# A change to a kernel

A Trainium2 kernel in raw Bass. Each change is traced through the code before it is run; then its result is given, and at the end why.

## The inputs

From the reference program:

~~~python
kernel_name = 'mk_cond_seq_d2_seqx_r4_b43e31'
~~~

The reference program's inputs, by name, type and shape:

~~~text
x: float32 [32, 256, 256]
cond_1024: float32 [32, 256]
L0_cond_w_norm1: float32 [256]
L0_cond_t1_w1: float32 [256, 256]
L0_cond_t1_b1: float32 [256]
L0_cond_t1_w2: float32 [256, 512]
L0_cond_t1_b2: float32 [512]
L0_cond_w_norm2: float32 [256]
L0_cond_t2_w1: float32 [256, 256]
L0_cond_t2_b1: float32 [256]
L0_cond_t2_w2: float32 [256, 512]
L0_cond_t2_b2: float32 [512]
L0_cond_wq: float32 [256, 256]
L0_cond_bq: float32 [256]
L0_cond_wk: float32 [256, 256]
L0_cond_bk: float32 [256]
L0_cond_wv: float32 [256, 256]
L0_cond_bv: float32 [256]
L0_cond_wo: float32 [256, 256]
L0_cond_bo: float32 [256]
L0_cond_w_gate: float32 [256, 1024]
L0_cond_w_up: float32 [256, 1024]
L0_cond_w_down: float32 [1024, 256]
L1_cond_ln_g: float32 [256]
L1_cond_ln_b: float32 [256]
L1_cond_Wg: float32 [256, 256]
L1_cond_bg: float32 [256]
L1_cond_Wb: float32 [256, 256]
L1_cond_bb: float32 [256]
L1_cond_Wqkv: float32 [768, 256]
L1_cond_bqkv: float32 [768]
L1_cond_Wp: float32 [256, 256]
L1_cond_bp: float32 [256]
L1_cond_W1: float32 [1024, 256]
L1_cond_b1: float32 [1024]
L1_cond_W2: float32 [256, 1024]
L1_cond_b2: float32 [256]
~~~

## The kernel

This version passes the check below. Parts that the changes do not touch are left out, as marked.

~~~python
from contextlib import ExitStack
import numpy as np
import concourse.bass as bass
from concourse import mybir
ALU = mybir.AluOpType
ACT = mybir.ActivationFunctionType
AX_X = mybir.AxisListType.X
F32 = mybir.dt.float32
F32R = mybir.dt.float32r
P = 128
B = 32
S = 256
D = 256
H = 16
HD = D // H
FF = 1024
KT = D // P
TT = S // P
FT = FF // P
PAIRS = FT // 2
# ... lines 21 to 23 left out
WCOLS = KT * 1024
EPS = 1e-5
RING = 3
FIRST_LOOPED, LAST_LOOPED = 3, 30
# ... lines 28 to 50 left out
class Events:
    def __init__(self, sem, layer):
# ... lines 53 to 55 left out
        self.gs_loaded = sem(f"gs_loaded{layer}")
        self.stack0 = sem(f"stack0{layer}")
# ... lines 58 to 64 stand in the diff
        self.exped = sem(f"exped{layer}")
        self.pv_made = sem(f"pv_made{layer}")
        self.o_taken = sem(f"o_taken{layer}")
        self.o_turned = sem(f"o_turned{layer}")
        self.o_normed = sem(f"o_normed{layer}")
        self.a_turned = sem(f"a_turned{layer}")
        self.a_high = sem(f"a_high{layer}")
        self.a_low = sem(f"a_low{layer}")
        self.out_made = sem(f"out_made{layer}")
        self.res_added = sem(f"res_added{layer}")
        self.msA = sem(f"msA{layer}")
        self.rstdA = sem(f"rstdA{layer}")
        self.scaledA = sem(f"scaledA{layer}")
        self.turnedA = sem(f"turnedA{layer}")
        self.affineA = sem(f"affineA{layer}")
        self.highA = sem(f"highA{layer}")
        self.lowA = sem(f"lowA{layer}")
        self.msB = sem(f"msB{layer}")
        self.rstdB = sem(f"rstdB{layer}")
        self.scaledB = sem(f"scaledB{layer}")
        self.turnedB = sem(f"turnedB{layer}")
        self.affineB = sem(f"affineB{layer}")
        self.highB = sem(f"highB{layer}")
        self.lowB = sem(f"lowB{layer}")
        self.qk_made = sem(f"qk_made{layer}")
        self.qk_biased = sem(f"qk_biased{layer}")
        self.coss = sem(f"coss{layer}")
        self.sins = sem(f"sins{layer}")
        self.roped = sem(f"roped{layer}")
        self.qk_high = sem(f"qk_high{layer}")
        self.qk_low = sem(f"qk_low{layer}")
        self.v_made = sem(f"v_made{layer}")
        self.v_taken = sem(f"v_taken{layer}")
        self.m_turned = sem(f"m_turned{layer}")
        self.m_taken = sem(f"m_taken{layer}")
        self.gate_made = sem(f"gate_made{layer}")
        self.up_made = sem(f"up_made{layer}")
        self.gelued = sem(f"gelued{layer}")
        self.multed = sem(f"multed{layer}")
# ... lines 104 to 110 stand in the diff
        self.finished = sem(f"finished{layer}")
        self.link = sem(f"link{layer}")
def build_program(nc, x, w_all, w_small, vecs, condT, rows, tables, out):
    mid = nc.dram_tensor("mid", (B, S, D), F32, kind="Internal").ap()
    gs_rows = nc.dram_tensor("gs_rows", (B, 2 * D), F32, kind="Internal").ap()
    with ExitStack() as ctx:
        def sb(name, shape, dt=F32):
            return ctx.enter_context(nc.sbuf_tensor(name, shape, dt))
        def sem(name):
            return ctx.enter_context(nc.semaphore(name))
        wh = [sb(f"wh{c}", [P, WCOLS], F32R) for c in range(4)]
        wl = [sb(f"wl{c}", [P, WCOLS], F32R) for c in range(4)]
# ... lines 123 to 129 left out
        hid_h = sb("hid_h", [P, FT, S], F32R)
        hid_l = sb("hid_l", [P, FT, S], F32R)
        probs = sb("probs", [P, 2, TT, 4, S])
        val = sb("val", [P, RING, TT, H, HD + 1])
        rope = sb("rope", [P, 2, S])
        x_in = sb("x_in", [P, TT, D])
        x_res = sb("x_res", [P, TT, D])
        x_mid = sb("x_mid", [P, TT, D])
        x_ffn = sb("x_ffn", [P, TT, D])
        xn = sb("xn", [P, TT, D])
        nf = sb("nf", [P, KT, S])
        nah, nal = sb("nah", [P, KT, S], F32R), sb("nal", [P, KT, S], F32R)
        nbh, nbl = sb("nbh", [P, KT, S], F32R), sb("nbl", [P, KT, S], F32R)
        qk = sb("qk", [P, KT, 2, S])
        qk_sw = sb("qk_sw", [P, 2, S])
        qk_hl = sb("qk_hl", [P, KT, 4, S], F32R)
        gated = sb("gated", [P, 2, 2, S])
        oT = sb("oT", [P, 4, S])
# ... lines 148 to 154 left out
        attn = xn
        xnA = [x_in, qk_sw]
# ... lines 157 to 164 left out
        mxT = sb("mxT", [8, 2, S], F32R)
        st6 = [sb("st6a", [P, TT, 6]), sb("st6b", [P, TT, 6])]
        mv = [sb("mva", [P, TT, 2]), sb("mvb", [P, TT, 2])]
        ms = [sb("msa", [P, TT]), sb("msb", [P, TT])]
        rstd = [sb("rstda", [P, TT]), sb("rstdb", [P, TT])]
        mhalf = sb("mhalf", [P, TT])
        zero = sb("zero", [P, TT])
# ... lines 172 to 177 stand in the diff
        vectors_in = sem("vectors_in")
        staged = [sem(f"chunk{c}_in") for c in range(4)]
# ... lines 180 to 195 left out
        ev = [Events(sem, 0), Events(sem, 1)]
        def at(b):
            return slice(b, b + 1) if isinstance(b, int) else bass.ds(b, 1)
        def act_of(b):
            return not isinstance(b, int) or 0 <= b < B
        def wait(eng, s, b, per, c):
            if isinstance(b, int):
                if b >= B:
                    b, c = B - 1, per
                if b * per + c > 0:
                    eng.wait_ge(s, b * per + c)
            elif per == 1:
                eng.wait_ge(s, b + c)
            else:
# ... lines 210 to 227 stand in the diff
            uses = USES[L]
            u = [x[0] for x in uses].index(name)
            return d_bank[(m * len(uses) + u) % 3]
        def wait_dense(eng, L, i, name):
            uses = USES[L]
            n = len(uses)
            u = [x[0] for x in uses].index(name)
            for back in range(1, 2 * n):
                k = u - 3 * back
                it, slot = k // n, k % n
# ... lines 238 to 244 stand in the diff
                wait(eng, s, b, per, c)
                return
# ... lines 247 to 253 stand in the diff
                    step(r + j, (FIRST_LOOPED + j) % RING)
            for i in range(LAST_LOOPED, last_iteration(L) + 1):
                step(i, i % RING)
        block = ctx.enter_context(nc.Block())
# ... lines 258 to 269 stand in the diff
            pe.wait_ge(consts, 3)
            pe.wait_ge(vectors_in, 16 * 5)
            for net in range(2):
                for m in range(KT):
                    for k in range(KT):
                        last = mm(bank[0][:, (net * 2 + m) * B:(net * 2 + m + 1) * B],
# ... lines 276 to 306 left out
            for L in range(2):
                n = ev[L]
                ah, al = wh[0], wl[0]
# ... lines 310 to 348 left out
                def o_turn(i, m, b, tt):
                    o = dense(L, i, m, f"o{tt}")
                    wait(pe, n.o_taken, b, 4, 4)
                    wait_dense(pe, L, i, f"o{tt}")
                    for g in range(4):
                        last = turn(o[:, g * P:(g + 1) * P], oT[:, g, tt * P:(tt + 1) * P])
                    last.then_inc(n.o_turned, 1)
                def x_turn(i, m, b, name, src, ready, per, made):
# ... lines 357 to 363 left out
                def project_qk(i, m, b, t):
# ... lines 365 to 374 left out
                def project_v(i, m, b):
# ... lines 376 to 382 left out
                def project_out(i, m, b):
# ... lines 384 to 387 left out
                    for tt in range(TT):
# ... lines 389 to 391 left out
                        last = mm(o[:, tt * D:(tt + 1) * D], ones_r[:, :], obias[:, L, :], start=False, stop=True,
                                  skip_group_check=True)
                    last.then_inc(n.out_made, 1)
                def max_turn(i, m, b, half):
# ... lines 396 to 402 left out
                def ffn_in(i, m, b, name, w_h, w_l, p, made):
                    o = dense(L, i, m, name)
                    if name == "G0":
                        wait(pe, n.highB, b, 1, 1)
                        wait(pe, n.lowB, b, 1, 1)
                    wait_dense(pe, L, i, name)
                    for f in range(2):
                        c = (2 * p + f) * P
# ... lines 411 to 427 stand in the diff
                        if act_of(i):
                            scores(i, r_s, h)
                        if act_of(i - 1):
# ... lines 431 to 469 stand in the diff
            V = nc.vector
# ... lines 471 to 534 left out
            for L in range(2):
# ... lines 536 to 550 left out
                def stats(b, which, src, made):
# ... lines 552 to 570 left out
                def scale_x(b, which, src, dst, ready, done):
# ... lines 572 to 579 left out
                def halves(b, hi, lo, ready, high, low, used):
                    wait(dve, ready, b, 2, 2)
                    used()
                    V.tensor_copy(hi[:, :, :], nf[:, :, :]).then_inc(high, 1)
                    wait(dve, high, b, 1, 1)
                    V.tensor_tensor(lo[:, :, :], nf[:, :, :], hi[:, :, :].bitcast(F32), ALU.subtract).then_inc(low, 1)
                def norm_o(i, m, b, tt):
# ... lines 587 to 598 left out
                def attn_low(i, m, b):
                    o = dense(L, i, m, "oT")
                    wait(dve, n.a_high, b, 1, 1)
                    wait(dve, n.out_made, b - 1, 1, 1)
                    V.tensor_tensor(atl[:, :, :], o[:, :].rearrange("p (t n) -> p t n", t=KT), ath[:, :, :].bitcast(F32),
                                    ALU.subtract).then_inc(n.a_low, 1)
                def add_res(i, m, b):
# ... lines 606 to 608 left out
                    if L == 0:
                        wait(dve, n.ffn_copied, b - 1, 1, 1)
                    else:
                        wait(dve, n.shifted, b - 1, 1, 1)
                    V.tensor_tensor(x_mid[:, :, :], o[:, :].rearrange("p (t n) -> p t n", t=TT), x_res[:, :, :],
                                    ALU.add).then_inc(n.res_added, 1)
# ... lines 615 to 637 stand in the diff
                    wait(dve, n.up_made, b, 4, p + 1)
                    V.tensor_tensor(gated[:, p % 2, :, :], gated[:, p % 2, :, :], o[:, :].rearrange("p (t n) -> p t n", t=2),
                                    ALU.mult).then_inc(n.multed, 1)
                def hid_lower(b, p):
                    wait(dve, n.h_high, b, 4, p + 1)
                    V.tensor_tensor(hid_l[:, 2 * p:2 * p + 2, :], gated[:, p % 2, :, :], hid_h[:, 2 * p:2 * p + 2, :].bitcast(F32),
                                    ALU.subtract).then_inc(n.h_low, 1)
                def scale_row(b):
                    wait(dve, n.scaledB, b, 2, 2)
                    wait(dve, n.gs_loaded, b, 16, 16)
# ... lines 648 to 706 stand in the diff
            A = nc.scalar.activation
# ... lines 708 to 719 left out
            for L in range(2):
# ... lines 721 to 733 left out
                def affine(i, m, b, name, which, made, done, free):
                    o = dense(L, i, m, name)
                    wait(act, made, b, 1, 1)
                    free()
                    for t in range(KT):
                        A(nf[:, t, :], o[:, t * S:(t + 1) * S], ACT.Identity, scale=mod[:, which, t, at(b)],
                          bias=mod[:, which + 1, t, at(b)]).then_inc(done, 1)
                def attn_high(i, m, b):
                    o = dense(L, i, m, "oT")
                    wait(act, n.a_turned, b, 1, 1)
                    wait(act, n.out_made, b - 1, 1, 1)
                    A(ath[:, :, :], o[:, :].rearrange("p (t n) -> p t n", t=KT), ACT.Copy).then_inc(n.a_high, 1)
# ... lines 746 to 756 stand in the diff
                          bias=vec[:, c:c + 1]).then_inc(n.qk_biased, 1)
                def qk_higher(b, t):
                    if L == 0:
                        wait(act, n.roped, b, 2, t + 1)
                    else:
                        wait(act, n.qk_biased, b, 4, 2 * t + 2)
                    wait(act, n.stack0 if t == 0 else n.stack1, b - 1, 96, 96)
                    A(qk_hl[:, t, 1:3, :], qk[:, t, :, :], ACT.Copy).then_inc(n.qk_high, 1)
                def take_m(i, m, b, half):
                    o = dense(L, i, m, "m" + "AB"[half])
                    wait(act, n.m_turned, b, 2, half + 1)
                    wait(act, n.rows0 if half == 0 else n.rows1, b - 1, 32, 32)
                    A(mxT[:, half, :], o[0:8, 0:S], ACT.Copy).then_inc(n.m_taken, 1)
                def take_v(i, m, b, r):
                    o = dense(L, i, m, "V")
                    wait(act, n.v_made, b, 1, 1)
                    wait(act, n.pv_made, b - RING, 4, 4)
                    A(val[:, r, :, :, 0:HD], o[:, :].rearrange("p (t h c) -> p t h c", t=TT, h=H),
                      ACT.Copy).then_inc(n.v_taken, 1)
                def gelu(i, m, b, p):
# ... lines 777 to 832 stand in the diff
            G = nc.gpsimd
            G.memset(ident[:, :], 0.0).then_inc(consts, 1)
            pool.wait_ge(consts, 2)
            G.affine_select(out=ident[:, :], in_=ident[:, :], compare_op=ALU.not_equal, fill=1.0, base=0,
                            pattern=[[-1, P]], channel_multiplier=1).then_inc(consts, 1)
            pool.wait_ge(presets, 2)
            for L in range(2):
                n = ev[L]
                def root(b, which, made, done, used, per):
                    wait(pool, made, b, 6, 6)
                    wait(pool, used, b - 1, per, per)
                    G.tensor_tensor(rstd[which][:, :], ms[which][:, :], mhalf[:, :], ALU.pow).then_inc(done, 1)
# ... lines 845 to 854 stand in the diff
                            wait(pool, n.gs_loaded, i - 2, 16, 16)
                            wait(pool, n.scaledB, i - 2, 2, 2)
                            wait(pool, n.stored, i - 3, 16, 16)
                            G.tensor_tensor(x_outs[1], x_mid[:, :, :], gs[:, 1:2, :].broadcast_to([P, TT, D]),
                                            ALU.add).then_inc(n.shifted, 1)
                            wait(pool, n.shifted, i - 2, 1, 1)
                            wait(pool, n.scaled_row, i - 2, 1, 1)
                            G.tensor_tensor(x_outs[1], x_outs[1], x_ffn[:, :, :], ALU.add).then_inc(n.finished, 1)
                    if L == 0:
# ... lines 864 to 869 stand in the diff
                            G.tensor_tensor(x_ffn[:, :, :], x_mid[:, :, :], zero[:, :].unsqueeze(2).broadcast_to([P, TT, D]),
                                            ALU.add).then_inc(n.ffn_copied, 1)
                run(pool, L, step)
        @block.sync
        def _(sp):
            for dst, src in ((vec[:, :], vecs), (cond[:, :, :], condT), (small[:, :, :], w_small), (bo_row, rows),
                             (rope[:, :, :], tables)):
                sp.dma_start(dst, src).then_inc(vectors_in, 16)
# ... lines 878 to 883 left out
            for L in range(2):
# ... lines 885 to 889 left out
                def load_x(b):
                    wait(sp, n.turnedA if L == 0 else n.scaledA, b - 1, 1 if L == 0 else 2, 1 if L == 0 else 2)
                    sp.dma_start(x_in[:, :, :], tokens(src, b)).then_inc(n.x_loaded, 16)
                def load_res(b):
                    wait(sp, n.res_added, b - 1, 1, 1)
                    sp.dma_start(x_res[:, :, :], tokens(src, b)).then_inc(n.res_loaded, 16)
                def load_gs(b):
                    wait(sp, n.finished, b - 1, 1, 1)
                    sp.dma_start(gs.rearrange("p a n -> p (a n)"),
                                 gs_rows[at(b), :].partition_broadcast(P)).then_inc(n.gs_loaded, 16)
# ... lines 900 to 907 stand in the diff
                    for par in range(2):
                        for piece, js in enumerate((slice(1, 3), slice(1, 4, 2), slice(0, 3, 2))):
                            p0 = 64 * par + HD * piece
                            sp.dma_start(stack[p0:p0 + HD, r, HALF * t:HALF * (t + 1), :, :].bitcast(F32),
                                         qk_hl[64 * par:64 * par + 64, t, js, :].bitcast(F32))\
                              .then_inc(n.stack0 if t == 0 else n.stack1, 16)
                def max_rows(b, r, half):
                    wait(sp, n.m_taken, b, 2, half + 1)
                    for par in range(2):
                        p0 = 64 * par + ROWS
                        sp.dma_start(stack[p0:p0 + 1, r, HALF * half:HALF * (half + 1), 0, :].bitcast(F32),
# ... lines 919 to 959 stand in the diff
                    for r in range(RING):
                        for par in range(2):
# ... lines 962 to 972 stand in the diff
def kernel(**inputs):
# ... lines 974 to 983 left out
    q1, k1, v1 = (qkv[:, :, j].reshape(D, D).T for j in range(3))
# ... lines 985 to 1021 left out
~~~

## The check

Each version is built for the chip and then run in the instruction-level simulator with its race detector on. The run must end, and the outputs must be finite and agree with the reference within bounds. A version can fail by a data race, a semaphore race, a deadlock, NaN or inf, wrong values, a read of memory that it has not written, or a refusal by the build. The simulator fills memory that was never written with NaN and refuses most reads of bytes that still belong to an earlier tile. The race detector takes semaphore waits and drains, with what follows from them, as order. Queue order serves between TensorE's matmuls and transposes, except in the row-tile case below; on another engine it does not order a compute instruction's write after an earlier compute instruction's read, whatever the distance. It also counts as data races, when nothing orders them, two engines on one PSUM bank and 32-partition quadrant, reads included; two matmuls from different row tiles of one tiling mode into one bank and quadrant; and two Pool instructions in which different Q7 cores both read or both write the same 16 partitions, the cores being counted from each operand's start partition. A wait on an engine's compute instruction covers its earlier compute instructions. Most reads of SBUF or PSUM bytes last written under another tensor's name are refused, padding included.

## Change 1, to the kernel above

~~~diff
--- before.py
+++ after.py
@@ -58,7 +58,7 @@
         self.stack1 = sem(f"stack1{layer}")
         self.rows0 = sem(f"rows0{layer}")
         self.rows1 = sem(f"rows1{layer}")
-        self.swapped = sem(f"swapped{layer}")
+        self.swapped = (sem(f"swapped0{layer}"), sem(f"swapped1{layer}"))
         self.s_made = sem(f"s_made{layer}")
         self.maxed = sem(f"maxed{layer}")
         self.t_made = sem(f"t_made{layer}")
@@ -104,7 +104,8 @@
         self.h_high = sem(f"h_high{layer}")
         self.h_low = sem(f"h_low{layer}")
         self.down_made = sem(f"down_made{layer}")
-        self.ffn_added = sem(f"ffn_added{layer}")
+        self.ffn_added0 = sem(f"ffn_added0{layer}")
+        self.ffn_added1 = sem(f"ffn_added1{layer}")
         self.ffn_copied = sem(f"ffn_copied{layer}")
         self.shifted = sem(f"shifted{layer}")
         self.scaled_row = sem(f"scaled_row{layer}")
@@ -172,6 +173,7 @@
         turn_mark = sb("turn_mark", [P, 1])
         rc = sb("rc", [P, TT, H])
         x_outs = [x_ffn, gated[:, 1]]
+        swaps = [qk_sw[:, :, :], gated[:, 1]]
         gs = gated[:, 0]
         bank = [ctx.enter_context(nc.psum_tensor(f"bank{k}", [P, 512], F32)) for k in range(8)]
         s_bank, t_bank, o_bank, d_bank = bank[0:2], bank[2:4], bank[4], bank[5:8]
@@ -210,18 +212,19 @@
                 eng.wait_ge(s, b * per + c)
         def ring_uses(L):
             n = ev[L]
-            uses = [("o0", -2, n.o_normed, 2, 1), ("o1", -2, n.o_normed, 2, 2), ("TA", 1, n.affineA, 2, 2),
-                    ("oT", -2, n.a_low, 1, 1), ("q0", 1, n.qk_biased, 4, 2), ("out", -2, n.res_added, 1, 1),
-                    ("q1", 1, n.qk_biased, 4, 4)]
             if L == 0:
-                uses += [("TB", -2, n.affineB, 2, 2), ("dn", -3, n.ffn_added, 1, 1)]
-            uses += [("mA", 0, n.m_taken, 2, 1), ("V", 1, n.v_taken, 1, 1)]
-            if L == 0:
-                uses += [("G0", -2, n.gelued, 4, 1), ("U0", -2, n.multed, 4, 1)]
-            uses += [("mB", 0, n.m_taken, 2, 2)]
-            if L == 0:
-                for p in range(1, PAIRS):
-                    uses += [(f"G{p}", -2, n.gelued, 4, p + 1), (f"U{p}", -2, n.multed, 4, p + 1)]
+                uses = [("out", -2, n.res_added, 1, 1), ("d0", -3, n.ffn_added0, 1, 1), ("q0", 1, n.qk_biased, 4, 2),
+                        ("q1", 1, n.qk_biased, 4, 4), ("TB", -2, n.affineB, 2, 2), ("d1", -3, n.ffn_added1, 1, 1),
+                        ("mA", 0, n.m_taken, 2, 1), ("V", 1, n.v_taken, 1, 1), ("TA", 2, n.affineA, 2, 2),
+                        ("G0", -2, n.gelued, 4, 1), ("U0", -2, n.multed, 4, 1), ("mB", 0, n.m_taken, 2, 2),
+                        ("G1", -2, n.gelued, 4, 2), ("U1", -2, n.multed, 4, 2), ("o0", -1, n.o_normed, 2, 1),
+                        ("o1", -1, n.o_normed, 2, 2), ("G2", -2, n.gelued, 4, 3), ("U2", -2, n.multed, 4, 3),
+                        ("oT", -1, n.a_low, 1, 1), ("G3", -2, n.gelued, 4, 4), ("U3", -2, n.multed, 4, 4)]
+            else:
+                uses = [("q0", 1, n.qk_biased, 4, 2), ("o0", -2, n.o_normed, 2, 1), ("o1", -2, n.o_normed, 2, 2),
+                        ("q1", 1, n.qk_biased, 4, 4), ("oT", -2, n.a_low, 1, 1), ("V", 1, n.v_taken, 1, 1),
+                        ("out", -2, n.res_added, 1, 1), ("mA", 0, n.m_taken, 2, 1), ("TA", 2, n.affineA, 2, 2),
+                        ("mB", 0, n.m_taken, 2, 2)]
             return uses
         USES = [ring_uses(0), ring_uses(1)]
         def dense(L, i, m, name):
@@ -238,7 +241,7 @@
                 _, off, s, per, c = uses[slot]
                 b = i + it + off
                 if isinstance(i, int):
-                    if i + it < -1:
+                    if i + it < -2:
                         return
                     if not act_of(b):
                         continue
@@ -247,7 +250,7 @@
         def last_iteration(L):
             return 34 if L == 0 else 33
         def run(eng, L, step):
-            for i in range(-1, FIRST_LOOPED):
+            for i in range(-2, FIRST_LOOPED):
                 step(i, i % RING)
             with eng.Fori(FIRST_LOOPED, LAST_LOOPED - RING + 1, RING) as r:
                 for j in range(RING):
@@ -258,12 +261,12 @@
         @block.tensor
         def _(pe):
             mm = nc.tensor.matmul
-            def exact(o, pairs, start=True):
+            def exact(o, pairs, start=True, stop=True):
                 n = len(pairs)
                 for k, ((ah, al), (bh, bl)) in enumerate(pairs):
                     mm(o, ah, bh, start=start and k == 0, stop=False, skip_group_check=True)
                     mm(o, al, bh, start=False, stop=False, skip_group_check=True)
-                    last = mm(o, ah, bl, start=False, stop=k == n - 1, skip_group_check=True)
+                    last = mm(o, ah, bl, start=False, stop=stop and k == n - 1, skip_group_check=True)
                 return last
             def turn(o, a):
                 return mm(o, a, ident[:, :], start=True, stop=True, is_transpose=True)
@@ -411,17 +414,55 @@
                         last = exact(o[:, f * S:(f + 1) * S], [((w(w_h, k, c, c + P), w(w_l, k, c, c + P)),
                                                                (nbh[:, k, :], nbl[:, k, :])) for k in range(KT)])
                     last.then_inc(made, 1)
-                def ffn_out(i, m, b):
-                    o = dense(L, i, m, "dn")
-                    wait(pe, n.h_low, b, 4, 4)
-                    wait(pe, n.h_high, b, 4, 4)
-                    wait_dense(pe, L, i, "dn")
-                    for tt in range(TT):
-                        c = slice(tt * P, (tt + 1) * P)
-                        last = exact(o[:, tt * D:(tt + 1) * D], [((hid_h[:, k, c], hid_l[:, k, c]),
-                                                                 (wh[3][:, k * D:(k + 1) * D], wl[3][:, k * D:(k + 1) * D]))
-                                                                for k in range(FT)])
-                    last.then_inc(n.down_made, 1)
+                def ffn_out(i, m, b, tt, part):
+                    o = dense(L, i, m, f"d{tt}")
+                    if tt == 0 and part == 0:
+                        wait(pe, n.h_low, b, 4, 4)
+                        wait(pe, n.h_high, b, 4, 4)
+                    if part == 0:
+                        wait_dense(pe, L, i, f"d{tt}")
+                    c = slice(tt * P, (tt + 1) * P)
+                    for k in range(part * FT // 2, (part + 1) * FT // 2):
+                        last = exact(o[:, 0:D], [((hid_h[:, k, c], hid_l[:, k, c]),
+                                                  (wh[3][:, k * D:(k + 1) * D], wl[3][:, k * D:(k + 1) * D]))],
+                                     start=k == 0, stop=k == FT - 1)
+                    if part == 1:
+                        last.then_inc(n.down_made, 1)
+                def ffn_pair(i, m, p):
+                    if act_of(i - 2):
+                        ffn_in(i, m, i - 2, f"G{p}", wh[1], wl[1], p, n.gate_made)
+                        ffn_in(i, m, i - 2, f"U{p}", wh[2], wl[2], p, n.up_made)
+                def dense_work(i, m, h):
+                    if L == 0:
+                        if h == 0 and act_of(i - 2):
+                            project_out(i, m, i - 2)
+                        if h in (1, 3, 6, 8) and act_of(i - 3):
+                            ffn_out(i, m, i - 3, h // 6, h in (3, 8))
+                        if h in (2, 4) and act_of(i + 1):
+                            project_qk(i, m, i + 1, h // 4)
+                        if h == 5 and act_of(i - 2):
+                            x_turn(i, m, i - 2, "TB", xn, n.scaledB, TT, n.turnedB)
+                        if h == 9 and act_of(i):
+                            max_turn(i, m, i, 0)
+                        if h == 10 and act_of(i + 1):
+                            project_v(i, m, i + 1)
+                        if h == 13 and act_of(i + 2):
+                            x_turn(i, m, i + 2, "TA", xnA[L], n.scaledA, TT, n.turnedA)
+                    else:
+                        if h in (0, 3) and act_of(i + 1):
+                            project_qk(i, m, i + 1, h // 3)
+                        if h in (1, 2) and act_of(i - 2):
+                            o_turn(i, m, i - 2, h - 1)
+                        if h == 4 and act_of(i - 2):
+                            x_turn(i, m, i - 2, "oT", attn, n.o_normed, TT, n.a_turned)
+                        if h == 6 and act_of(i + 1):
+                            project_v(i, m, i + 1)
+                        if h == 7 and act_of(i - 2):
+                            project_out(i, m, i - 2)
+                        if h == 9 and act_of(i):
+                            max_turn(i, m, i, 0)
+                        if h == 11 and act_of(i + 2):
+                            x_turn(i, m, i + 2, "TA", xnA[L], n.scaledA, TT, n.turnedA)
                 def step(i, m):
                     r_s, r_t = m, (m - 1) % RING
                     for h in range(H):
@@ -431,39 +472,22 @@
                             scores_t(i - 1, r_t, h)
                             if h in (5, 9, 13):
                                 pv(i - 1, r_t, h // 4 - 1)
-                        if h == 0 and act_of(i - 2):
-                            o_turn(i, m, i - 2, 0)
-                        if h == 1 and act_of(i - 2):
-                            o_turn(i, m, i - 2, 1)
-                        if h == 2 and act_of(i + 1):
-                            x_turn(i, m, i + 1, "TA", xnA[L], n.scaledA, TT, n.turnedA)
-                        if h == 3 and act_of(i - 2):
-                            x_turn(i, m, i - 2, "oT", attn, n.o_normed, TT, n.a_turned)
-                        if h == 4 and act_of(i + 1):
-                            project_qk(i, m, i + 1, 0)
-                        if h == 5 and act_of(i - 2):
-                            project_out(i, m, i - 2)
-                        if h == 6 and act_of(i + 1):
-                            project_qk(i, m, i + 1, 1)
-                        if L == 0 and h == 8 and act_of(i - 2):
-                            x_turn(i, m, i - 2, "TB", xn, n.scaledB, TT, n.turnedB)
-                        if L == 0 and h == 8 and act_of(i - 3):
-                            ffn_out(i, m, i - 3)
-                        if h == 9 and act_of(i):
-                            max_turn(i, m, i, 0)
-                        if h == 12 and act_of(i + 1):
-                            project_v(i, m, i + 1)
-                    if L == 0 and act_of(i - 2):
-                        ffn_in(i, m, i - 2, "G0", wh[1], wl[1], 0, n.gate_made)
-                        ffn_in(i, m, i - 2, "U0", wh[2], wl[2], 0, n.up_made)
+                        dense_work(i, m, h)
+                    if L == 0:
+                        ffn_pair(i, m, 0)
                     if act_of(i):
                         max_turn(i, m, i, 1)
                     if act_of(i - 1):
                         pv(i - 1, r_t, 3)
-                    if L == 0 and act_of(i - 2):
-                        for p in range(1, PAIRS):
-                            ffn_in(i, m, i - 2, f"G{p}", wh[1], wl[1], p, n.gate_made)
-                            ffn_in(i, m, i - 2, f"U{p}", wh[2], wl[2], p, n.up_made)
+                    if L == 0:
+                        ffn_pair(i, m, 1)
+                        if act_of(i - 1):
+                            o_turn(i, m, i - 1, 0)
+                            o_turn(i, m, i - 1, 1)
+                        ffn_pair(i, m, 2)
+                        if act_of(i - 1):
+                            x_turn(i, m, i - 1, "oT", attn, n.o_normed, TT, n.a_turned)
+                        ffn_pair(i, m, 3)
                 run(pe, L, step)
         @block.vector
         def _(dve):
@@ -615,23 +639,22 @@
                     wait(dve, n.res_added, b, 1, 1)
                 def times_cos(b, t):
                     wait(dve, n.qk_biased, b, 4, 2 * t + 2)
-                    wait(dve, n.swapped, b, 128, 64 * t + 64)
+                    wait(dve, n.swapped[t], b, 64, 64)
                     V.tensor_tensor(qk[:, t, :, :], qk[:, t, :, :], rope[:, 0:1, :].broadcast_to([P, 2, S]),
                                     ALU.mult).then_inc(n.coss, 1)
                 def times_sin(b, t):
-                    wait(dve, n.swapped, b, 128, 64 * t + 64)
-                    V.tensor_tensor(qk_sw[:, :, :], qk_sw[:, :, :], rope[:, 1:2, :].broadcast_to([P, 2, S]),
-                                    ALU.mult).then_inc(n.sins, 1)
+                    wait(dve, n.swapped[t], b, 64, 64)
+                    V.tensor_tensor(swaps[t], swaps[t], rope[:, 1:2, :].broadcast_to([P, 2, S]), ALU.mult).then_inc(n.sins, 1)
                 def qk_lower(b, t):
                     wait(dve, n.qk_high, b, 2, t + 1)
                     V.tensor_tensor(qk_hl[:, t, 0:4:3, :], qk[:, t, :, :], qk_hl[:, t, 1:3, :].bitcast(F32),
                                     ALU.subtract).then_inc(n.qk_low, 1)
-                def add_ffn(i, m, b):
-                    o = dense(L, i, m, "dn")
-                    wait(dve, n.down_made, b, 1, 1)
-                    wait(dve, n.ffn_copied, b, 1, 1)
-                    V.tensor_tensor(x_ffn[:, :, :], o[:, :].rearrange("p (t n) -> p t n", t=TT), x_ffn[:, :, :],
-                                    ALU.add).then_inc(n.ffn_added, 1)
+                def add_ffn(i, m, b, tt):
+                    o = dense(L, i, m, f"d{tt}")
+                    wait(dve, n.down_made, b, 2, tt + 1)
+                    if tt == 0:
+                        wait(dve, n.ffn_copied, b, 1, 1)
+                    V.tensor_tensor(x_ffn[:, tt, :], o[:, 0:D], x_ffn[:, tt, :], ALU.add).then_inc(n.ffn_added1 if tt else n.ffn_added0, 1)
                 def gate_up(i, m, b, p):
                     o = dense(L, i, m, f"U{p}")
                     wait(dve, n.gelued, b, 4, p + 1)
@@ -648,59 +671,77 @@
                     V.tensor_tensor(xn2[:, :, :], xn2[:, :, :], gs[:, 0:1, :].broadcast_to([P, TT, D]),
                                     ALU.mult).then_inc(n.scaled_row, 1)
                 xn2 = x_ffn
+                def input_halves(i):
+                    def used(b=i + 1):
+                        wait(dve, n.v_made, b, 1, 1)
+                    halves(i + 2, nah, nal, n.affineA, n.highA, n.lowA, used)
+                def ffn_mult(i, m, p):
+                    if act_of(i - 2):
+                        gate_up(i, m, i - 2, p)
+                        hid_lower(i - 2, p)
+                def more_of_layer1(i, m, h):
+                    if h == 1 and act_of(i - 2):
+                        add_res(i, m, i - 2)
+                        stats(i - 2, 1, x_mid, n.msB)
+                    if h == 3 and act_of(i - 2):
+                        wait(dve, n.a_turned, i - 2, 1, 1)
+                        scale_x(i - 2, 1, x_mid, xn, n.rstdB, n.scaledB)
+                    if h in (5, 9) and act_of(i - 3):
+                        add_ffn(i, m, i - 3, h // 6)
+                    if h in (6, 8) and act_of(i + 1):
+                        times_cos(i + 1, h // 8)
+                        times_sin(i + 1, h // 8)
+                    if h == 7 and act_of(i - 2):
+                        def usedb(b=i - 3):
+                            wait(dve, n.up_made, b, 4, 4)
+                        halves(i - 2, nbh, nbl, n.affineB, n.highB, n.lowB, usedb)
+                    if h in (10, 12) and act_of(i + 1):
+                        qk_lower(i + 1, h // 12)
+                    if h == 10 and act_of(i + 2):
+                        stats(i + 2, 0, x_in, n.msA)
+                    if h == 12 and act_of(i + 2):
+                        scale_x(i + 2, 0, x_in, xnA[L], n.rstdA, n.scaledA)
+                def more_of_layer2(i, m, h):
+                    if h in (1, 2) and act_of(i - 2):
+                        norm_o(i, m, i - 2, h - 1)
+                    if h in (3, 6) and act_of(i + 1):
+                        qk_lower(i + 1, h // 6)
+                    if h == 5 and act_of(i - 2):
+                        attn_low(i, m, i - 2)
+                    if h == 6 and act_of(i + 2):
+                        stats(i + 2, 0, x_in, n.msA)
+                    if h == 8 and act_of(i - 2):
+                        add_res(i, m, i - 2)
+                        stats(i - 2, 1, x_mid, n.msB)
+                    if h == 9 and act_of(i + 2):
+                        wait(dve, n.turnedA, i + 1, 1, 1)
+                        scale_x(i + 2, 0, x_in, xnA[L], n.rstdA, n.scaledA)
+                    if h == 11 and act_of(i - 2):
+                        wait(dve, n.finished, i - 3, 1, 1)
+                        scale_x(i - 2, 1, x_mid, xn2, n.rstdB, n.scaledB)
+                        scale_row(i - 2)
+                    if h == 12 and act_of(i + 2):
+                        input_halves(i)
                 def step(i, m):
                     for h in range(H):
                         if act_of(i):
                             maxima(i, h)
-                        if h == 0 and act_of(i + 1):
-                            stats(i + 1, 0, x_in, n.msA)
-                        if h == 1:
-                            if act_of(i - 2):
-                                norm_o(i, m, i - 2, 0)
-                            if act_of(i + 1):
-                                if L == 1:
-                                    wait(dve, n.turnedA, i, 1, 1)
-                                scale_x(i + 1, 0, x_in, xnA[L], n.rstdA, n.scaledA)
-                        if h == 2 and act_of(i - 2):
-                            norm_o(i, m, i - 2, 1)
-                        if h == 3 and act_of(i + 1):
-                            def used(b=i):
-                                wait(dve, n.v_made, b, 1, 1)
-                            halves(i + 1, nah, nal, n.affineA, n.highA, n.lowA, used)
-                        if h == 4 and act_of(i - 2):
-                            attn_low(i, m, i - 2)
-                        if h == 6:
-                            if act_of(i - 2):
-                                add_res(i, m, i - 2)
-                                stats(i - 2, 1, x_mid, n.msB)
-                        if h == 7 and act_of(i - 2):
-                            if L == 0:
-                                wait(dve, n.a_turned, i - 2, 1, 1)
-                                scale_x(i - 2, 1, x_mid, xn, n.rstdB, n.scaledB)
-                            else:
-                                wait(dve, n.finished, i - 3, 1, 1)
-                                scale_x(i - 2, 1, x_mid, xn2, n.rstdB, n.scaledB)
-                                scale_row(i - 2)
-                        if L == 0 and h == 9 and act_of(i - 3):
-                            add_ffn(i, m, i - 3)
-                        if L == 0 and h == 8 and act_of(i + 1):
-                            times_cos(i + 1, 0)
-                            times_sin(i + 1, 0)
-                        if L == 0 and h == 10 and act_of(i - 2):
-                            def usedb(b=i - 3):
-                                wait(dve, n.up_made, b, 4, 4)
-                            halves(i - 2, nbh, nbl, n.affineB, n.highB, n.lowB, usedb)
-                        if L == 0 and h == 12 and act_of(i + 1):
-                            times_cos(i + 1, 1)
-                            times_sin(i + 1, 1)
-                        if h == (12 if L == 0 else 8) and act_of(i + 1):
-                            qk_lower(i + 1, 0)
-                        if h == (15 if L == 0 else 10) and act_of(i + 1):
-                            qk_lower(i + 1, 1)
-                    if L == 0 and act_of(i - 2):
-                        for p in range(PAIRS):
-                            gate_up(i, m, i - 2, p)
-                            hid_lower(i - 2, p)
+                        if L == 0:
+                            more_of_layer1(i, m, h)
+                        else:
+                            more_of_layer2(i, m, h)
+                    if L == 0:
+                        if act_of(i + 2):
+                            input_halves(i)
+                        ffn_mult(i, m, 0)
+                        ffn_mult(i, m, 1)
+                        if act_of(i - 1):
+                            norm_o(i, m, i - 1, 0)
+                            norm_o(i, m, i - 1, 1)
+                        ffn_mult(i, m, 2)
+                        if act_of(i - 1):
+                            attn_low(i, m, i - 1)
+                        ffn_mult(i, m, 3)
                 run(dve, L, step)
         @block.scalar
         def _(act):
@@ -746,11 +787,9 @@
                 def qk_bias(i, m, b, t):
                     o = dense(L, i, m, f"q{t}")
                     wait(act, n.qk_made, b, 2, t + 1)
-                    if L == 0 and t == 0:
-                        wait(act, n.roped, b - 1, 2, 2)
                     wait(act, n.qk_low, b - 1, 2, t + 1)
                     if L == 0 and t == 1:
-                        wait(act, n.roped, b, 2, 1)
+                        wait(act, n.h_low, b - 4, 4, 4)
                     for q in range(2):
                         c = V_BQK[L] + 2 * t + q
                         A(qk[:, t, q, :], o[:, q * S:(q + 1) * S], ACT.Identity,
@@ -777,56 +816,79 @@
                     o = dense(L, i, m, f"G{p}")
                     wait(act, n.gate_made, b, 4, p + 1)
                     wait(act, n.h_low, b, 4, p - 1)
+                    if p == 1:
+                        wait(act, n.roped, b + 3, 2, 2)
                     A(gated[:, p % 2, :, :], o[:, :].rearrange("p (t n) -> p t n", t=2), ACT.Gelu).then_inc(n.gelued, 1)
                 def hid_higher(b, p):
                     wait(act, n.multed, b, 4, p + 1)
-                    wait(act, n.down_made, b - 1, 1, 1)
+                    wait(act, n.down_made, b - 1, 2, 2)
                     A(hid_h[:, 2 * p:2 * p + 2, :], gated[:, p % 2, :, :], ACT.Copy).then_inc(n.h_high, 1)
+                def input_affine(i, m):
+                    def free_a(b=i + 1):
+                        wait(act, n.lowA, b, 1, 1)
+                        if L == 0:
+                            wait(act, n.lowB, b - 3, 1, 1)
+                    affine(i, m, i + 2, "TA", 0 if L == 0 else 4, n.turnedA, n.affineA, free_a)
+                def more_of_layer1(i, m, h):
+                    if h in (3, 5) and act_of(i + 1):
+                        qk_bias(i, m, i + 1, h // 5)
+                    if h == 6 and act_of(i - 2):
+                        def free_b(b=i + 1):
+                            wait(act, n.lowA, b, 1, 1)
+                        affine(i, m, i - 2, "TB", 2, n.turnedB, n.affineB, free_b)
+                    if h in (9, 11) and act_of(i + 1):
+                        qk_higher(i + 1, h // 11)
+                    if h == 10 and act_of(i):
+                        take_m(i, m, i, 0)
+                    if h == 11 and act_of(i + 1):
+                        take_v(i, m, i + 1, (m + 1) % RING)
+                    if h == 14 and act_of(i + 2):
+                        input_affine(i, m)
+                def more_of_layer2(i, m, h):
+                    if h in (1, 4) and act_of(i + 1):
+                        qk_bias(i, m, i + 1, h // 4)
+                    if h in (2, 5) and act_of(i + 1):
+                        qk_higher(i + 1, h // 5)
+                    if h == 4 and act_of(i - 2):
+                        attn_high(i, m, i - 2)
+                    if h == 7 and act_of(i + 1):
+                        take_v(i, m, i + 1, (m + 1) % RING)
+                    if h == 10 and act_of(i):
+                        take_m(i, m, i, 0)
+                    if h == 11 and act_of(i + 2):
+                        input_affine(i, m)
+                def ffn_gelu(i, m, p):
+                    if act_of(i - 2):
+                        gelu(i, m, i - 2, p)
+                def ffn_high(i, p):
+                    if act_of(i - 2):
+                        hid_higher(i - 2, p)
                 def step(i, m):
                     for h in range(H):
                         if act_of(i - 1):
                             exps(i - 1, h)
                             if h in (6, 10, 14):
                                 take_o(i - 1, h // 4 - 1)
-                        if h == 2 and act_of(i + 1):
-                            def free_a(b=i):
-                                wait(act, n.lowA, b, 1, 1)
-                                if L == 0:
-                                    wait(act, n.lowB, b - 3, 1, 1)
-                            affine(i, m, i + 1, "TA", 0 if L == 0 else 4, n.turnedA, n.affineA, free_a)
-                        if h == 3 and act_of(i - 2):
-                            attn_high(i, m, i - 2)
-                        if h == 5 and act_of(i + 1):
-                            qk_bias(i, m, i + 1, 0)
-                        if h == (9 if L == 0 else 7) and act_of(i + 1):
-                            qk_bias(i, m, i + 1, 1)
-                        if L == 1 and h == 7 and act_of(i + 1):
-                            qk_higher(i + 1, 0)
-                        if L == 1 and h == 9 and act_of(i + 1):
-                            qk_higher(i + 1, 1)
-                        if L == 0 and h == 9 and act_of(i - 2):
-                            def free_b(b=i + 1):
-                                wait(act, n.lowA, b, 1, 1)
-                            affine(i, m, i - 2, "TB", 2, n.turnedB, n.affineB, free_b)
-                        if h == 10 and act_of(i):
-                            take_m(i, m, i, 0)
-                        if L == 0 and h == 12 and act_of(i + 1):
-                            qk_higher(i + 1, 0)
-                        if h == 13 and act_of(i + 1):
-                            take_v(i, m, i + 1, (m + 1) % RING)
-                        if L == 0 and h == 14 and act_of(i + 1):
-                            qk_higher(i + 1, 1)
-                    if L == 0 and act_of(i - 2):
-                        gelu(i, m, i - 2, 0)
+                        if L == 0:
+                            more_of_layer1(i, m, h)
+                        else:
+                            more_of_layer2(i, m, h)
+                    if L == 0:
+                        ffn_gelu(i, m, 0)
                     if act_of(i):
                         take_m(i, m, i, 1)
                     if act_of(i - 1):
                         take_o(i - 1, 3)
-                    if L == 0 and act_of(i - 2):
-                        for p in range(PAIRS):
-                            hid_higher(i - 2, p)
-                            if p + 1 < PAIRS:
-                                gelu(i, m, i - 2, p + 1)
+                    if L == 0:
+                        ffn_high(i, 0)
+                        ffn_gelu(i, m, 1)
+                        ffn_high(i, 1)
+                        ffn_gelu(i, m, 2)
+                        if act_of(i - 1):
+                            attn_high(i, m, i - 1)
+                        ffn_high(i, 2)
+                        ffn_gelu(i, m, 3)
+                        ffn_high(i, 3)
                 run(act, L, step)
         @block.gpsimd
         def _(pool):
@@ -845,10 +907,10 @@
                 def rope_sum(b, t):
                     wait(pool, n.coss, b, 2, t + 1)
                     wait(pool, n.sins, b, 2, t + 1)
-                    G.tensor_tensor(qk[:, t, :, :], qk[:, t, :, :], qk_sw[:, :, :], ALU.add).then_inc(n.roped, 1)
+                    G.tensor_tensor(qk[:, t, :, :], qk[:, t, :, :], swaps[t], ALU.add).then_inc(n.roped, 1)
                 def step(i, m):
-                    if act_of(i + 1):
-                        root(i + 1, 0, n.msA, n.rstdA, n.scaledA, 2)
+                    if L == 1 and act_of(i + 2):
+                        root(i + 2, 0, n.msA, n.rstdA, n.scaledA, 2)
                     if act_of(i - 2):
                         root(i - 2, 1, n.msB, n.rstdB, n.scaledB, 2)
                         if L == 1:
@@ -864,6 +926,8 @@
                         if act_of(i + 1):
                             rope_sum(i + 1, 0)
                             rope_sum(i + 1, 1)
+                        if act_of(i + 2):
+                            root(i + 2, 0, n.msA, n.rstdA, n.scaledA, 2)
                         if act_of(i - 2):
                             wait(pool, n.stored, i - 3, 16, 16)
                             wait(pool, n.res_added, i - 2, 1, 1)
@@ -900,8 +964,8 @@
                 def swap(b, t):
                     wait(sp, n.qk_biased, b, 4, 2 * t + 2)
                     for q in range(4):
-                        sp.dma_start(qk_sw[32 * q:32 * q + 32, :, :],
-                                     qk[32 * (q ^ 1):32 * (q ^ 1) + 32, t, :, :]).then_inc(n.swapped, 16)
+                        sp.dma_start(swaps[t][32 * q:32 * q + 32, :, :],
+                                     qk[32 * (q ^ 1):32 * (q ^ 1) + 32, t, :, :]).then_inc(n.swapped[t], 16)
                 def build_stack(b, r, t):
                     wait(sp, n.qk_low, b, 2, t + 1)
                     wait(sp, n.t_made, b - RING, H, H)
@@ -919,41 +983,42 @@
                                      mxT[HALF * par:HALF * (par + 1), half, :].bitcast(F32))\
                           .then_inc(n.rows0 if half == 0 else n.rows1, 16)
                 def store(b):
-                    wait(sp, n.ffn_added if L == 0 else n.finished, b, 1, 1)
+                    wait(sp, n.ffn_added1 if L == 0 else n.finished, b, 1, 1)
                     sp.dma_start(tokens(dst, b), x_outs[L][:, :, :]).then_inc(n.stored, 16)
                 def step(i, m):
-                    if act_of(i + 2):
-                        load_x(i + 2)
                     if L == 0:
-                        if act_of(i + 1):
-                            swap(i + 1, 0)
+                        if act_of(i + 2):
+                            load_x(i + 2)
                         if act_of(i - 1):
                             load_res(i - 1)
                         if act_of(i + 1):
+                            swap(i + 1, 0)
                             swap(i + 1, 1)
                         if act_of(i - 3):
                             store(i - 3)
+                        if act_of(i + 1):
+                            build_stack(i + 1, (m + 1) % RING, 0)
                         if act_of(i):
                             max_rows(i, m, 0)
                         if act_of(i + 1):
-                            build_stack(i + 1, (m + 1) % RING, 0)
                             build_stack(i + 1, (m + 1) % RING, 1)
                     else:
-                        if act_of(i - 1):
-                            load_res(i - 1)
+                        if act_of(i + 2):
+                            load_x(i + 2)
+                        if act_of(i - 2):
+                            load_gs(i - 2)
                         if act_of(i + 1):
                             build_stack(i + 1, (m + 1) % RING, 0)
                             build_stack(i + 1, (m + 1) % RING, 1)
+                        if act_of(i - 1):
+                            load_res(i - 1)
+                        if act_of(i):
+                            max_rows(i, m, 0)
                         if act_of(i - 2):
                             store(i - 2)
-                        if act_of(i - 1):
-                            load_gs(i - 1)
-                        if act_of(i):
-                            max_rows(i, m, 0)
                     if act_of(i):
                         max_rows(i, m, 1)
                 if L == 0:
-                    load_x(0)
                     sp.wait_ge(split, 8)
                     sp.wait_ge(row_made, 1)
                     sp.wait_ge(consts, 3)
@@ -962,11 +1027,10 @@
                             p0 = 64 * par + ROWS
                             sp.dma_start(stack[p0:p0 + 1, r, :, 1, :].bitcast(F32), ones[0:SLOTS, :]).then_inc(ones_in, 16)
                 else:
-                    sp.wait_ge(ev[0].down_made, B)
+                    sp.wait_ge(ev[0].down_made, 2 * B)
                     sp.dma_start(stage2[:, :], w_all[4]).then_inc(staged2, 16)
                     sp.wait_ge(ev[0].stored, 16 * B)
                     sp.dma_start(bo_row, rows).then_inc(staged2, 16)
-                    load_x(0)
                 run(sp, L, step)
             sp.wait_ge(ev[1].stored, 16 * B)
     return nc
~~~

### Trace

1. Hunks in order.
- `swapped` becomes a pair; `ffn_added` becomes `ffn_added0` and `ffn_added1`.
- `swaps = [qk_sw, gated[:, 1]]` is added.
- `ring_uses` is reordered: 21 uses in layer 0, 10 in layer 1. The early cutoff and the first trip become -2.
- `exact` gets `stop`. `ffn_out` is split into two banks' worth and two parts.
- PE `step` becomes `dense_work` plus `ffn_pair`; `o_turn` and `oT` of layer 0 move to batch i-1, TA to batch i+2.
- DVE, ACT and Pool steps follow; `qk_bias` and `gelu` trade waits.
- `hid_higher` and SP use the doubled `down_made`. SP is reordered and both `load_x(0)` calls go.

2. Does the ring order equal PE's issue order? Layer 0 issues out (h0), d0 (h1, h3), q0 (h2), q1 (h4), TB (h5), d1 (h6, h8), mA (h9), V (h10), TA (h13), G0, U0, mB, G1, U1, o0, o1, G2, U2, oT, G3, U3. That is the list. With 21 uses, the bank index is u % 3: out 0, d0 1, q0 2, q1 0, TB 1, d1 2. While d0 is open from h1 to h3, only q0 runs, in index 2. The next writer of index 1 is TB at h5, after `part == 1`. Layer 1 issues q0, o0, o1, q1, oT, V, out, mA, TA, mB, as listed; 10m mod 3 equals 10i mod 3, so banks rotate without a break.

3. Are the release offsets right? At i=10, `out` (u=0) goes back to slot 18 with it=-1: oT, offset -1, batch 8, which was issued in step 9 for batch i-1=8. d0 goes back to G3 batch 7, and q0 to U3 batch 7. TB waits d0's `ffn_added0` of batch 7, TA waits d1's, mB waits TA's `affineA` of batch 12, o0 waits mB, and U2 waits o0 of batch 9. At i=-2, TA finds d1 (batch -5) and q0 (batch -1) inactive, then i+it=-3 returns. At i=-1, TA finds q0 of batch 0. At i=31, mB skips TA of batch 33 and lands on d1 of batch 28, the previous user of that bank.

4. Split accumulation. `part*FT//2` gives k=0..3, then 4..7; `start=k == 0` only for the first matmul, `stop=k == FT - 1` only on the last. The PSUM page says a start clears bits only over its own bank and quadrants, so q0 leaves d0's bits alone. `down_made` rises twice per batch; `add_ffn` waits 2b+1 and 2b+2, `hid_higher` waits `b - 1, 2, 2`, SP waits `2 * B`. The counts agree.

5. Does `gated[:, 1]` collide with the FFN? In step 10, `swap(11, 1)` waits `qk_biased`; `qk_bias(11, 1)` first waits `n.h_low, b - 4, 4, 4`, batch 7, whose last use of the buffer was in step 9. `hid_lower` waited `h_high`, so gelu, multiply, copy and subtract of p=3 are all covered. The next writer, `gelu(8, p=1)`, waits `n.roped, b + 3, 2, 2`, batch 11, after Pool's read. For b=29..31, b+3 clamps to the final count. For b below 4 no FFN came earlier, so the missing wait is right. The view is [P, 2, S], the shape of `qk_sw`.

6. The removed `roped` waits protected `qk_sw`. With b=11, t=0: `qk_low, b - 1, 2, 1` implies `qk_high` of (10, 0), whose ACT instruction waited `roped` 2·10+1. Pool's read of `swaps[0]` is therefore done before `swap(11, 0)` writes. For t=1, `qk_low` 2 implies `roped` 2. The two swaps may fly together, but each has its own semaphore, waited at 64(b+1), so the counts cannot mix.

7. `xn` serves as attention and as TB input. In step 10, `norm_o(9)` writes `xn` at the end; PE read it for TB of batch 8 at h5. Some of `norm_o`'s lines are left out, yet DVE's own `halves(8, nbh...)` at h7 waited `affineB` of 8, which waited `turnedB`. Then `scale_x(9)` in step 11 waits `a_turned` of 9, printed.

8. `nf`, `nah`, `nbh`. TB's affine of 8 at h6 waits `lowA` of 11, made at the end of step 9. TA's affine of 12 at h14 waits `lowA` of 11 and `lowB` of 8 (DVE h7). `input_halves` waits `v_made` of 11 before overwriting `nah`. All hold.

9. `x_mid`: `add_res(8)` overwrites it after Pool's `ffn_copied` of 7; DVE's own earlier read in `scale_x(7)` is covered because the step-9 `halves` waited on `affineB` of 7, downstream of `scaledB`. `x_ffn`: `store` waits `ffn_added1`, which covers the earlier half, and Pool's copy waits `stored`.

10. Layer 0 deadlock, step 10. PE h0 out needs oT of step 9; DVE h1 `add_res(8)`; ACT h3 and h5 biases after PE h2 and h4; SP swaps after `load_res(9)`, which needs DVE h1; DVE h6 and h8 rotate; Pool's root of 8 (msB, DVE h1) precedes its sums; ACT h9 and h11; DVE h10 and h12; Pool root of 12 after the sums, before DVE h12's scale; PE h13. SP's `store(7)` needs DVE h9, before `build_stack(11, 0)` at DVE h10. Nothing points backward.

11. Tail of that step. PE: pair 1, o0, o1, pair 2, oT, pair 3. ACT: gelu 2, `attn_high`, high 2, gelu 3. DVE: mult 1, `norm_o`, mult 2, `attn_low`, mult 3. U2 needs `norm_o`, which needs `o_turn` after `take_o(9, 3)`, which precedes high 0. mult 2's `hid_lower` needs high 2, after `attn_high`, after PE's oT; PE's oT needs only `norm_o`. G3 waits gelu 2, U3 waits mult 2. No cycle.

12. Layer 1. `load_gs(8)` needs `finished` of 7, from step 9, and store(7) already waited on that. Pool does root of 12 (DVE h6) before root of 8 (DVE h8); DVE h9 and h11 use them. TA at PE h11 needs DVE h9, ACT h11 follows, DVE h12 halves. `store(8)` precedes only `max_rows(10, 1)`, needed in step 11.

13. Edges. `load_x(0)` now runs in step -2, with no wait at b-1=-1; in layer 1 it still follows `ev[0].stored`. Loop i ends at 29, so i+2=31 is valid. Step 34 finishes `ffn_out(31)`. Divisions select t correctly: 2//4, 4//4; 6//8, 8//8; 9//11, 11//11. Prologue bank use and parts of `stats` and `take_o` are left out.

14. Weighing. No fault was found. The riskiest access is the swap DMA into `gated[:, 1]`, closed by `wait(act, n.h_low, b - 4, 4, 4)` before and `wait(act, n.roped, b + 3, 2, 2)` after. The remaining risk lies in unseen lines; the forecast is a pass.

Verdict before the run: it passes the check (chance of passing: 84 in 100).

### Result

The version passed the check.

## Why change 1 passed

A near version failed with a semaphore race:

~~~text
SemaphoreRace: DVE (I-5739) waits for semaphore $134 swapped0 >= 64, which can be met by SP (I-10528) (incremented it to 16), SP (I-10529) (incremented it to 32), SP (I-10530) (incremented it to 48), SP (I-10531) (incremented it to 64) and also by SP (I-10533) (incremented it to 80), SP (I-10534) (incremented it to 96), SP (I-10535) (incremented it to 112), SP (I-10536) (incremented it to 128): on hardware the wait may pass after either.
~~~

From that version to this one:

~~~diff
--- before.py
+++ after.py
@@ -59,5 +59,5 @@
         self.rows0 = sem(f"rows0{layer}")
         self.rows1 = sem(f"rows1{layer}")
-        self.swapped = sem(f"swapped{layer}")
+        self.swapped = (sem(f"swapped0{layer}"), sem(f"swapped1{layer}"))
         self.s_made = sem(f"s_made{layer}")
         self.maxed = sem(f"maxed{layer}")
@@ -640,9 +640,9 @@
                 def times_cos(b, t):
                     wait(dve, n.qk_biased, b, 4, 2 * t + 2)
-                    wait(dve, n.swapped, b, 128, 64 * t + 64)
+                    wait(dve, n.swapped[t], b, 64, 64)
                     V.tensor_tensor(qk[:, t, :, :], qk[:, t, :, :], rope[:, 0:1, :].broadcast_to([P, 2, S]),
                                     ALU.mult).then_inc(n.coss, 1)
                 def times_sin(b, t):
-                    wait(dve, n.swapped, b, 128, 64 * t + 64)
+                    wait(dve, n.swapped[t], b, 64, 64)
                     V.tensor_tensor(swaps[t], swaps[t], rope[:, 1:2, :].broadcast_to([P, 2, S]), ALU.mult).then_inc(n.sins, 1)
                 def qk_lower(b, t):
@@ -966,5 +966,5 @@
                     for q in range(4):
                         sp.dma_start(swaps[t][32 * q:32 * q + 32, :, :],
-                                     qk[32 * (q ^ 1):32 * (q ^ 1) + 32, t, :, :]).then_inc(n.swapped, 16)
+                                     qk[32 * (q ^ 1):32 * (q ^ 1) + 32, t, :, :]).then_inc(n.swapped[t], 16)
                 def build_stack(b, r, t):
                     wait(sp, n.qk_low, b, 2, t + 1)
~~~

The easiest place to break was the pair of rotation swaps. The earlier kernel used one `swapped` semaphore safely because `qk_bias` for t=1 held `wait(act, n.roped, b, 2, 1)`. `swap(b, 1)` could therefore not start before DVE's t=0 wait and multiply were over.

Change 1 removes that wait and gives t=1 its own buffer, `gated[:, 1]`, so both swaps can be in flight at once.

The near version kept the shared count. DVE's `swapped0 >= 64`, the t=0 target of batch 0, could be met by I-10528 to I-10531 (16 to 64) and also by I-10533 to I-10536 (80 to 128). These are likely `swap(0, 0)` and `swap(0, 1)`.

The deciding rule is behind the message: when a `>=` wait counts DMA increments, an increment that it does not count must be ordered after the wait or after the increments that the wait counts. The DMA page gives the chip's reason: two DMAs in flight on one semaphore can fill each other's count before either has fully landed.

Here `.then_inc(n.swapped[t], 16)` and `wait(dve, n.swapped[t], b, 64, 64)` separate the counts. Across batches, `wait(act, n.qk_low, b - 1, 2, t + 1)` orders the next swap of that t behind DVE's earlier waits. The bytes of `gated[:, 1]` are held by `wait(act, n.h_low, b - 4, 4, 4)` and `wait(act, n.roped, b + 3, 2, 2)`.

The trace in hindsight. Step 6 decided it: the swaps "may fly together, but each has its own semaphore", which is what the near version lacked. It did not spell out why successive batches on one of those semaphores cannot mix, though the `qk_low` chain it quotes does that. Step 5 closed the new buffer on both sides. Steps 7 and 13 named left-out lines of `norm_o`, `stats`, `take_o` and the prologue; the pass settles those doubts for the simulator's check. A chip run is not run.

To carry over. When a change removes a wait so that two DMAs counted by different waits on one semaphore can be in flight together, check that each has its own semaphore and that the next batch's increments are still ordered after the earlier wait or after the increments that it counts.
